# A change to a kernel

A Trainium2 kernel in raw Bass. Each change is traced through the code before it is run; then its result is given, and at the end why.

## The inputs

The reference program's inputs, by name, type and shape:

~~~text
L0_attn_x: float32 [32, 256, 128]
L0_attn_Wq: float32 [128, 128]
L0_attn_bq: float32 [128]
L0_attn_Wk: float32 [128, 128]
L0_attn_bk: float32 [128]
L0_attn_Wv: float32 [128, 128]
L0_attn_bv: float32 [128]
L0_attn_Wo: float32 [128, 128]
L0_attn_bo: float32 [128]
L0_ffn_w_router: float32 [128, 8]
L0_ffn_w1: float32 [8, 128, 256]
L0_ffn_w3: float32 [8, 128, 256]
L0_ffn_w2: float32 [8, 256, 128]
L0_ffn_sw1: float32 [128, 256]
L0_ffn_sw3: float32 [128, 256]
L0_ffn_sw2: float32 [256, 128]
~~~

## The kernel

This version passes the check below. Parts that the changes do not touch are left out, as marked.

~~~python
from contextlib import ExitStack
import concourse.bass as bass
from concourse import mybir
F32 = mybir.dt.float32
F32R = mybir.dt.float32r
BF16 = mybir.dt.bfloat16
U32 = mybir.dt.uint32
ALU = mybir.AluOpType
ACT = mybir.ActivationFunctionType
AX = mybir.AxisListType
P = 128
BANK = 512
NJ = 4
ROWS = P // NJ
EPS = 1e-5
MASKED = -3.0e38
def program(nc, x, wq, bq, wk, bk, wv, bv, wo, bo, w_router, w1, w3, w2, sw1, sw3, sw2, out):
    B, S, D = x.shape
    E, _, HID = w1.shape
    HD = 8
    H = D // HD
    NG = H // NJ
    SEQS = 2
    T = SEQS * S
    NT = T // P
    QT = S // P
    GROUPS = B // SEQS
    NE = E + 1
    NH = HID // P
    STEPS = NE * NH
    PAIRS = NG * SEQS * NJ // 2
    UNITS = SEQS * 3
    SLOTS = 4
    SCALE = float(HD) ** -0.5
    ONE = 3 * NJ * HD
    ROWS_M = 2 * NJ
    assert D == P and T == BANK and QT == 2 and NH == 2 and GROUPS % 2 == 0 and E == 8
    x_v = x.rearrange("(g s) (t p) d -> g p (s t) d", s=SEQS, p=P)
    out_v = out.rearrange("(g s) (t p) d -> g p (s t) d", s=SEQS, p=P)
    with ExitStack() as ctx:
        def sb(name, shape, dt=F32):
            return ctx.enter_context(nc.sbuf_tensor(name, shape, dt))
        def sem(name):
            return ctx.enter_context(nc.semaphore(name))
# ... lines 45 to 51 left out
        woT = sb("woT", [P, P])
        bqk = sb("bqk", [P, 2])
        bv_b, bo_b = sb("bv_b", [P, P]), sb("bo_b", [P, P])
        ident, identb = sb("ident", [P, P]), sb("identb", [P, P], BF16)
        causal = sb("causal", [P, 4, P], BF16)
        onecol = sb("onecol", [P, NJ])
        iota8 = sb("iota8", [P, E])
        minushalf = sb("minushalf", [P, NT])
# ... lines 60 to 67 left out
        qkhi = [sb(f"qkhi{i}", [P, T], F32R) for i in range(2)]
        qklo = [sb(f"qklo{i}", [P, T], F32R) for i in range(2)]
        qst = [sb(f"qst{i}", [P, NG, T], F32R) for i in range(2)]
        kbd = sb("kbd", [P, NJ, NG, T], F32R)
        va = [sb(f"va{i}", [P, NT, H, ROWS]) for i in range(2)]
        mx = sb("mx", [P, NG, NT, NJ])
        mcol = sb("mcol", [P, 2, NT, NJ, 2])
        pt = sb("pt", [P, SLOTS, 2, 3 * P])
        oT = sb("oT", [P, NG, T])
        rec, on = sb("rec", [P, NT, H]), sb("on", [P, NT, D])
        onT = sb("onT", [P, T])
# ... lines 79 to 90 left out
        A = [ctx.enter_context(nc.psum_tensor(f"A{i}", [P, 2, BANK], F32)) for i in range(2)]
        Y = [ctx.enter_context(nc.psum_tensor(f"Y{i}", [P, BANK], F32)) for i in range(2)]
        M = [ctx.enter_context(nc.psum_tensor(f"M{i}", [P, BANK], F32)) for i in range(2)]
        d_watt, d_w1, d_w3, d_w2, d_bias = sem("d_watt"), sem("d_w1"), sem("d_w3"), sem("d_w2"), sem("d_bias")
        c_ident, c_small, c_kzero = sem("c_ident"), sem("c_small"), sem("c_kzero")
# ... lines 96 to 99 left out
        waited = sem("waited")
# ... lines 101 to 105 left out
        var_done = sem("var_done")
        rstd_done = sem("rstd_done")
# ... lines 108 to 112 left out
        qk_full = sem("qk_full")
        qk_hi = sem("qk_hi")
        qk_split = sem("qk_split")
        qk_stacked = sem("qk_stacked")
# ... lines 117 to 119 left out
        routed = sem("routed")
        gap_exp = sem("gap_exp")
        qk_scores = sem("qk_scores")
        max_done = sem("max_done")
        m_split = sem("m_split")
        mT_full = sem("mT_full")
        m_rows = sem("m_rows")
# ... lines 127 to 135 left out
        onT_copied = sem("onT_copied")
# ... lines 137 to 142 left out
        STACKS = 16 * (3 + 3 * NJ)
        ROUTE = 2 * NT + 9
        YADDS = E * NT + 1
        PER_SLOT = 2
        EARLY = 2
        X_AT, V_AT, QK_AT = 2, 4, 7
        FIRST = 4
        SLOTS_G = UNITS // PER_SLOT
        MAX_SLOTS = NG * SLOTS_G + 2
        USES = [("xT", 0), ("vr", 0), ("vr", 1), ("qk", 0), ("qk", 1)]
        USES += [("oN", t) for t in range(NT)] + [("onT", 0)]
        FINISH = set(USES[5:])
        for slot in range(MAX_SLOTS):
# ... lines 156 to 160 left out
        assert len(USES) % 2 == 0
        def bank(use):
            return M[USES.index(use) % 2]
        def freed(use, n, group):
            at = USES.index(use)
            before = [k for k in range(at % 2, at, 2) if (group if USES[k] in FINISH else n) is not None]
            if before:
                kind, k = USES[before[-1]]
                base = n if (kind, k) not in FINISH else group
            elif group is None:
                return None
            else:
                kind, k = USES[len(USES) - 2 + at % 2]
                base = group
            done, each = {"xT": (xT_hi, 1), "qk": (qk_split, 2), "vr": (lg_copied, 2), "oN": (on_done, NT),
                          "onT": (onT_copied, 1), "scores": (max_done, NG * UNITS), "mT": (m_rows, NG)}[kind]
            return done, base * each + k + 1
        def bank_free(pe, use, n, group):
            wait = freed(use, n, group)
            if wait:
                pe.wait_ge(*wait)
        def over_groups(eng, step):
            step(0, None, 1)
            with eng.Fori(0, GROUPS // 2 - 1) as i:
                step(i * 2 + 1, i * 2, 0)
                step(i * 2 + 2, i * 2 + 1, 1)
            step(GROUPS - 1, GROUPS - 2, 0)
            step(None, GROUPS - 1, 1)
        def has_next(n):
            return n is not None and not (isinstance(n, int) and n == GROUPS - 1)
        def x_count(n, par):
            return None if n is None else 8 * n + (8 if par else 16)
        block = ctx.enter_context(nc.Block())
        @block.sync
        def _(sp):
            for s in stored:
                sp.sem_inc(s, 16)
            sp.dma_start(xin[0][:], x_v[0]).then_inc(x_in[0], 16)
            for n, w in enumerate((wq, wk, wv, wo)):
                sp.dma_start(wraw[:, n, :], w).then_inc(d_watt, 16)
            sp.dma_start(wvr[:, P:P + E], w_router).then_inc(d_watt, 16)
            for n, b in enumerate((bq, bk)):
                for j in range(NJ):
                    sp.dma_start(bqk[ROWS * j:ROWS * j + ROWS, n:n + 1],
                                 b[ROWS * j:ROWS * j + ROWS].rearrange("(g d) -> d g", d=HD),
                                 allow_slow_non_contiguous=True).then_inc(d_bias, 16)
            for b, t in ((bv, bv_b), (bo, bo_b)):
                sp.dma_start(t[:], b.partition_broadcast(P)).then_inc(d_bias, 16)
            for raw, w, sw, there in ((w1raw, w1, sw1, d_w1), (w3raw, w3, sw3, d_w3)):
                sp.dma_start(raw[:, 0:E, :], w.rearrange("e d h -> d e h")).then_inc(there, 16)
                sp.dma_start(raw[:, E, :], sw).then_inc(there, 16)
            sp.dma_start(xin[1][:], x_v[1]).then_inc(x_in[1], 16)
            def stack_q(n, par):
                sp.wait_ge(qk_split, 2 * n + 1)
                for r, part in enumerate((qkhi[0], qkhi[0], qklo[0])):
                    sp.dma_start(qst[par][NJ * HD * r:NJ * HD * (r + 1)].bitcast(F32), part[:].bitcast(F32))\
                      .then_inc(qk_stacked, 16)
            def stack_k(n, group):
                sp.wait_ge(qk_split, 2 * n + 2)
                sp.sem_inc(waited)
                if group is None:
                    sp.wait_ge(c_kzero, 1 + NJ)
                else:
                    sp.wait_ge(kq_scores, PAIRS * (group + 1))
                for r, part in enumerate((qkhi[1], qklo[1], qkhi[1])):
                    for j in range(NJ):
                        at = HD * (NJ * r + j)
                        sp.dma_start(kbd[at:at + HD, j].bitcast(F32), part[ROWS * j:ROWS * (j + 1), :].bitcast(F32))\
                          .then_inc(qk_stacked, 16)
            def step(n, group, par):
                if group is None:
                    stack_q(n, 1 - par)
                    stack_k(n, group)
                    sp.wait_ge(wexp_split, 2)
                    for e in range(E):
                        sp.dma_start(w2s[:, e], w2[e].rearrange("(a p) d -> p a d", p=P)).then_inc(d_w2, 16)
                    sp.dma_start(w2s[:, E], sw2.rearrange("(a p) d -> p a d", p=P)).then_inc(d_w2, 16)
                    return
                if has_next(n):
                    sp.wait_ge(xn_done, NT * (group + 1))
                    sp.wait_ge(xres_done, group + 1)
                    sp.dma_start(xin[par][:], x_v[bass.ds(n + 1, 1)].rearrange("o p t d -> (o p) t d"))\
                      .then_inc(x_in[par], 16)
                if n is not None:
                    stack_q(n, 1 - par)
                    stack_k(n, group)
                sp.wait_ge(y_added, 1 + YADDS * (group + 1))
                sp.dma_start(out_v[bass.ds(group, 1)].rearrange("o p t d -> (o p) t d"), res[par][:])\
                  .then_inc(stored[par], 16)
            over_groups(sp, step)
            for s in stored:
                sp.wait_ge(s, 16 + 16 * GROUPS // 2)
        @block.gpsimd
        def _(pool):
            nc.gpsimd.memset(ident[:], 0.0).then_inc(c_ident, 1)
            nc.gpsimd.memset(identb[:], 0.0).then_inc(c_small, 1)
            nc.gpsimd.memset(causal[:], 0.0).then_inc(c_small, 1)
            pool.wait_ge(c_ident, 1)
            nc.gpsimd.affine_select(out=ident[:], in_=ident[:], compare_op=ALU.not_equal, fill=1.0, base=0,
                                    pattern=[[-1, P]], channel_multiplier=1).then_inc(c_ident, 1)
            nc.gpsimd.memset(minushalf[:], -0.5).then_inc(c_small, 1)
            pool.wait_ge(c_small, 3)
            nc.gpsimd.affine_select(out=identb[:], in_=identb[:], compare_op=ALU.not_equal, fill=1.0, base=0,
                                    pattern=[[-1, P]], channel_multiplier=1).then_inc(c_small, 1)
            nc.gpsimd.affine_select(out=causal[:], in_=causal[:], compare_op=ALU.is_ge, fill=MASKED, base=0,
                                    pattern=[[0, 4], [-1, P]], channel_multiplier=1).then_inc(c_small, 1)
            nc.gpsimd.iota(iota8[:], pattern=[[1, E]], base=0, channel_multiplier=0,
                           allow_small_or_imprecise_dtypes=True).then_inc(c_small, 1)
            def xres_of(n, par, count):
                pool.wait_ge(x_in[par], count)
                nc.gpsimd.tensor_tensor(xres[par][:], xin[par][:],
                                        bo_b[:].unsqueeze(1).broadcast_to([P, NT, D]), ALU.add).then_inc(xres_done, 1)
            def inverse_deviation(n):
                pool.wait_ge(var_done, n + 1)
                nc.gpsimd.tensor_tensor(rstd[:], vareps[:], minushalf[:], ALU.pow).then_inc(rstd_done, 1)
            def mask(group, p):
                pool.wait_ge(exp_done, PAIRS * group + p + 1)
                pool.sem_inc(waited)
                diag = pt[:, p % SLOTS, :, 0:2 * P]
                nc.gpsimd.affine_select(out=diag, in_=diag, compare_op=ALU.is_ge, fill=0.0, base=0,
                                        pattern=[[0, 2], [0, 2], [1, P]], channel_multiplier=-1).then_inc(p_masked, 1)
            def step(n, group, par):
                count = x_count(n, 1 - par)
                if group is None:
                    inverse_deviation(n)
                    nc.gpsimd.memset(kbd[0:ONE].bitcast(F32), 0.0).then_inc(c_kzero, 1)
                    pool.wait_ge(d_bias, 16 * (2 * NJ + 2))
                    xres_of(n, 1 - par, count)
                    inverse_deviation(n + 1)
                    return
                for p in range(PAIRS):
                    mask(group, p)
                if n is not None:
                    xres_of(n, 1 - par, count)
                if has_next(n):
                    inverse_deviation(n + 1)
            over_groups(pool, step)
        @block.scalar
        def _(act):
            def split_x(n, par):
                act.wait_ge(xT_copied, n + 1)
                nc.scalar.activation(xThi[par][:], bank(("xT", 0))[:], ACT.Copy).then_inc(xT_hi, 1)
            def exp_pair(group, p):
                act.wait_ge(kq_scores, PAIRS * group + p + 1)
                nc.scalar.activation(pt[:, p % SLOTS], A[p % 2][:, :, 0:3 * P], ACT.Exp, scale=SCALE)\
                  .then_inc(exp_done, 1)
            def rows_of_max(n, par, g):
                act.wait_ge(mT_full, NG * n + g + 1)
                nc.scalar.activation(qst[par][ONE:ONE + ROWS_M, g, :], bank(("mT", g))[0:ROWS_M, :],
                                     ACT.Copy).then_inc(m_rows, 1)
            def hi_of_qk(n):
                for o in range(2):
                    act.wait_ge(qk_full, 2 * n + o + 1)
                    if o == 0 and not (isinstance(n, int) and n == 0):
                        act.wait_ge(qk_stacked, STACKS * n)
                    nc.scalar.activation(qkhi[o][:], bank(("qk", o))[:], ACT.Identity,
                                         bias=bqk[:, o:o + 1]).then_inc(qk_hi, 1)
            def step(n, group, par):
                if group is None:
                    act.wait_ge(c_onecol, 1)
                    for j in range(NJ):
                        nc.scalar.activation(kbd[ONE:ONE + ROWS_M, j].rearrange("p g t -> p (g t)"),
                                             onecol[ONE:ONE + ROWS_M, j:j + 1].broadcast_to([ROWS_M, NG * T]),
                                             ACT.Copy).then_inc(c_kzero, 1)
                    act.wait_ge(wT_copied, 2)
                    nc.scalar.activation(wqkhi[:], wqk[:], ACT.Copy).then_inc(wqk_hi, 1)
                    split_x(n, 1 - par)
                    act.wait_ge(d_bias, 16 * (2 * NJ + 2))
                    hi_of_qk(n)
                    for hi, raw, there in ((w1hi, w1raw, d_w1), (w3hi, w3raw, d_w3)):
                        act.wait_ge(there, 32)
                        nc.scalar.activation(hi[:], raw, ACT.Copy).then_inc(wexp_hi, 1)
                    for g in range(NG):
                        rows_of_max(n, 1 - par, g)
                    for p in range(EARLY):
                        exp_pair(n, p)
                    return
                for p in range(EARLY, PAIRS):
                    exp_pair(group, p)
                    if p == EARLY:
                        act.wait_ge(routed, ROUTE * group + 2 * NT + 2)
                        nc.scalar.activation(expgap[:], gap[:], ACT.Exp).then_inc(gap_exp, 1)
                    if p == X_AT and n is not None:
                        split_x(n, 1 - par)
                    if p == QK_AT + 1 and n is not None:
                        hi_of_qk(n)
                    if p % 4 == 2 and p > 4:
                        copy_o(act, group, p // 4 - 1)
                for s in range(STEPS):
                    act.wait_ge(h1_full, STEPS * group + s + 1)
                    nc.scalar.activation(act1[s % 2][:], A[s % 2][:, 0, :], ACT.Silu).then_inc(silu_done, 1)
                    if s == 0:
                        copy_o(act, group, NG - 1)
                    if s == 3:
                        act.wait_ge(onT_full, group + 1)
                        nc.scalar.activation(onT[:], bank(("onT", 0))[:], ACT.Copy).then_inc(onT_copied, 1)
                    g, k = divmod(s - FIRST, SLOTS_G)
                    if n is not None and g > 0 and k == 1:
                        rows_of_max(n, 1 - par, g - 1)
                if n is not None:
                    for p in range(EARLY):
                        exp_pair(n, p)
            def copy_o(act, group, g):
                act.wait_ge(o_full, NG * group + g + 1)
                nc.scalar.activation(oT[:, g, :], Y[g % 2][:], ACT.Copy).then_inc(o_copied, 1)
            over_groups(act, step)
        @block.vector
        def _(dve):
# ... lines 369 to 380 left out
            def value_padding():
                for i in range(2):
                    nc.vector.memset(va[i][:], 0.0).then_inc(c_va, 1)
                dve.wait_ge(c_va, 2)
                for i in range(2):
                    nc.vector.memset(va[i][:, :, :, HD:HD + 1], 1.0).then_inc(c_va, 1)
            def one_columns():
                dve.wait_ge(c_ident, 2)
                nc.vector.tensor_reduce(onecol[:], ident[:, ONE:ONE + ROWS_M].rearrange("p (j r) -> p j r", r=2),
                                        AX.X, ALU.add).then_inc(c_onecol, 1)
            def norm_stats(n, par, count):
                dve.wait_ge(x_in[par], count)
                for t in range(NT):
                    nc.vector.bn_stats(stats[:, t, :], xin[par][:, t, :]).then_inc(stats_done, 1)
                dve.wait_ge(stats_done, NT * (n + 1))
                dve.sem_inc(waited)
                for t in range(NT):
                    nc.vector.bn_aggr(mv[:, t, :], stats[:, t, :]).then_inc(mv_done, 1)
                dve.wait_ge(mv_done, NT * (n + 1))
                nc.vector.tensor_scalar(vareps[:], mv[:, :, 1], EPS, None, ALU.add).then_inc(var_done, 1)
            def norm_apply(n, par):
                dve.wait_ge(rstd_done, n + 1)
                for t in range(NT):
                    nc.vector.tensor_scalar(xn[:, t, :], xin[par][:, t, :], mv[:, t, 0:1], rstd[:, t:t + 1],
                                            ALU.subtract, ALU.mult).then_inc(xn_done, 1)
            def copy_x(n, par):
                dve.wait_ge(xT_full, n + 1)
                nc.vector.tensor_copy(xT[par][:], bank(("xT", 0))[:]).then_inc(xT_copied, 1)
            def lo_of_x(n, par):
                dve.wait_ge(xT_hi, n + 1)
                nc.vector.tensor_tensor(xTlo[par][:], xT[par][:], xThi[par][:].bitcast(F32),
                                        ALU.subtract).then_inc(xT_split, 1)
            def lo_of_qk(n, o):
                dve.wait_ge(qk_hi, 2 * n + o + 1)
                nc.vector.scalar_tensor_tensor(out=qklo[o][:], in0=bank(("qk", o))[:], scalar=bqk[:, o:o + 1],
                                               in1=qkhi[o][:].bitcast(F32), op0=ALU.add, op1=ALU.subtract)\
                  .then_inc(qk_split, 1)
            def copy_v(n, par, k):
                dve.wait_ge(vr_full, 2 * n + k + 1)
                src = bank(("vr", k))[:, 0:2 * (P + E)].rearrange("p (t c) -> p t c", t=2)
                for t in range(2):
                    last = nc.vector.tensor_tensor(va[par][:, 2 * k + t, :, 0:HD],
                                                   src[:, t, 0:P].rearrange("p (h d) -> p h d", d=HD),
                                                   bv_b[:].rearrange("p (h d) -> p h d", d=HD), ALU.add)
                last.then_inc(v_copied, 1)
                nc.vector.tensor_copy(lg[par][:, 2 * k:2 * k + 2, :], src[:, :, P:P + E]).then_inc(lg_copied, 1)
# ... lines 427 to 458 left out
            def row_maxima(n, k):
                b, u = divmod(k % UNITS, 3)
                g = k // UNITS
                src = bank(("scores", k))
                dve.wait_ge(qk_scores, UNITS * NG * n + k + 1)
                if u == 0:
                    o, i = mx[:, g, QT * b, :], src[:].rearrange("p (j k) -> p j k", j=NJ)
                else:
                    o, i = mx[:, g, QT * b + 1, 2 * u - 2:2 * u], src[:].rearrange("p (j k) -> p j k", j=2)
                nc.vector.reduce_max(o, i, AX.X).then_inc(max_done, 1)
            def split_max(n, g):
                hi, lo = mcol[:, g % 2, :, :, 0], mcol[:, g % 2, :, :, 1]
                dve.wait_ge(max_done, UNITS * (NG * n + g + 1))
                nc.vector.tensor_scalar(hi.bitcast(F32R), mx[:, g], -1.0, None, ALU.mult).then_inc(m_split, 1)
                dve.wait_ge(m_split, 2 * (NG * n + g) + 1)
                nc.vector.scalar_tensor_tensor(out=lo.bitcast(F32R), in0=mx[:, g], scalar=-1.0, in1=hi, op0=ALU.mult,
                                               op1=ALU.subtract).then_inc(m_split, 1)
            def maxima(n, slot):
                g, k = divmod(slot, SLOTS_G)
                if g < NG:
                    for u in range(PER_SLOT):
                        row_maxima(n, PER_SLOT * slot + u)
                    if k == SLOTS_G - 1:
                        split_max(n, g)
            def normalise(group, t):
                src = bank(("oN", t))[:].rearrange("p (g j r) -> p g j r", g=NG, r=ROWS)
                dve.wait_ge(oN_full, NT * group + t + 1)
                r = rec[:, t, :].rearrange("p (g j) -> p g j", j=NJ)
                nc.vector.reciprocal(r, src[:, :, :, HD]).then_inc(rec_done, 1)
                dve.wait_ge(rec_done, NT * group + t + 1)
                nc.vector.tensor_tensor(on[:, t, :].rearrange("p (j g d) -> p g j d", g=NG, d=HD), src[:, :, :, 0:HD],
                                        r.unsqueeze(3).broadcast_to([P, NG, NJ, HD]), ALU.mult).then_inc(on_done, 1)
            def hidden(group, s):
                dve.wait_ge(h3_full, STEPS * group + s + 1)
                dve.wait_ge(silu_done, STEPS * group + s + 1)
                nc.vector.tensor_tensor(hid[s // NH % 2][:, s % NH, :], act1[s % 2][:], A[s % 2][:, 1, :],
                                        ALU.mult).then_inc(hid_done, 1)
            def add_expert(group, par, e):
                dve.wait_ge(y_full, NE * group + e + 1)
                if e == 0:
                    dve.wait_ge(xres_done, group + 1)
                if e < E:
                    for t in range(NT):
                        if e > 0:
                            dve.wait_ge(y_added, 1 + YADDS * group + NT * (e - 1) + t + 1)
                        before = xres[par] if e == 0 else acc
                        nc.vector.scalar_tensor_tensor(out=acc[:, t, :], in0=Y[e % 2][:, t * D:(t + 1) * D],
                                                       scalar=cw[:, t, e:e + 1], in1=before[:, t, :],
                                                       op0=ALU.mult, op1=ALU.add).then_inc(y_added, 1)
                else:
                    dve.wait_ge(y_added, 1 + YADDS * group + NT * E)
                    dve.wait_ge(stored[par], 16 + 8 * group - (8 if par else 0))
                    nc.vector.tensor_tensor(res[par][:], acc[:], Y[e % 2][:].rearrange("p (t d) -> p t d", d=D),
                                            ALU.add).then_inc(y_added, 1)
            def step(n, group, par):
                count = x_count(n, 1 - par)
                if group is None:
                    one_columns()
                    norm_stats(n, 1 - par, count)
                    attention_weights()
                    norm_apply(n, 1 - par)
                    value_padding()
                else:
                    route_top(group, par)
                if n is not None:
                    copy_x(n, 1 - par)
                if group is not None:
                    route_gates(group)
                if n is not None:
                    lo_of_x(n, 1 - par)
                    if group is None:
                        dve.wait_ge(d_bias, 16 * (2 * NJ + 2))
                    copy_v(n, 1 - par, 0)
                    copy_v(n, 1 - par, 1)
                    lo_of_qk(n, 0)
                    lo_of_qk(n, 1)
                if group is None:
                    for k, (lo, raw, hi) in enumerate(((w1lo, w1raw, w1hi), (w3lo, w3raw, w3hi))):
                        dve.wait_ge(wexp_hi, k + 1)
                        nc.vector.tensor_tensor(lo[:], raw, hi[:].bitcast(F32), ALU.subtract).then_inc(wexp_split, 1)
                    for slot in range(MAX_SLOTS):
                        maxima(n, slot)
                    norm_stats(n + 1, par, 16)
                    norm_apply(n + 1, par)
                    return
                for e in range(NE):
                    for hh in range(NH):
                        s = NH * e + hh
                        hidden(group, s)
                        if s in (1, 2):
                            normalise(group, 2 * s - 2)
                            normalise(group, 2 * s - 1)
                        if n is not None and 0 <= s - FIRST < MAX_SLOTS:
                            maxima(n, s - FIRST)
                    if e > 0:
                        add_expert(group, par, e - 1)
                if has_next(n):
                    norm_stats(n + 1, par, x_count(n + 1, par))
                add_expert(group, par, NE - 1)
                if has_next(n):
                    norm_apply(n + 1, par)
            over_groups(dve, step)
        @block.tensor
        def _(pe):
            pe.wait_ge(c_ident, 2)
            pe.wait_ge(d_watt, 16 * 5)
            for k in range(4):
                last = nc.tensor.transpose(A[0][:, 0, k * P:(k + 1) * P], wraw[:, k, :], ident[:])
            last.then_inc(wT_ready, 1)
            def three(o, hi, lo, xhi, xlo):
                nc.tensor.matmul(o, hi, xhi, start=True, stop=False)
                nc.tensor.matmul(o, hi, xlo, start=False, stop=False)
                return nc.tensor.matmul(o, lo, xhi, start=False, stop=True)
            def transpose_x(n, group):
                bank_free(pe, ("xT", 0), n, group)
                pe.wait_ge(xn_done, NT * (n + 1))
                for t in range(NT):
                    last = nc.tensor.transpose(bank(("xT", 0))[:, t * P:(t + 1) * P], xn[:, t, :], ident[:])
                last.then_inc(xT_full, 1)
            def project_qk(n, group, par):
                pe.wait_ge(xT_split, n + 1)
                for o in range(2):
                    bank_free(pe, ("qk", o), n, group)
                    three(bank(("qk", o))[:], wqkhi[:, o, :], wqklo[:, o, :], xThi[par][:], xTlo[par][:])\
                        .then_inc(qk_full, 1)
            def project_v(n, group, par):
                pe.wait_ge(xT_copied, n + 1)
                for k in range(2):
                    bank_free(pe, ("vr", k), n, group)
                    for t in range(2):
                        last = nc.tensor.matmul(bank(("vr", k))[:, t * (P + E):(t + 1) * (P + E)],
                                                xT[par][:, (2 * k + t) * P:(2 * k + t + 1) * P], wvr[:],
                                                start=True, stop=True)
                    last.then_inc(vr_full, 1)
            def scores(n, group, par, k):
                g = k // UNITS
                b, u = divmod(k % UNITS, 3)
                if k == 0:
                    pe.wait_ge(qk_stacked, STACKS * (n + 1))
                o = bank(("scores", k))
                bank_free(pe, ("scores", k), n, group)
                at = b * S + (P if u else 0)
                q, keys = qst[par][0:ONE, g, at:at + P], kbd[0:ONE, :, g]
                if u == 0:
                    nc.tensor.matmul(o[:].rearrange("p (j k) -> p j k", j=NJ), q, keys[:, :, at:at + P],
                                     start=True, stop=False)
                    last = nc.tensor.matmul(o[:].rearrange("p (j k) -> p j k", j=NJ), identb[:], causal[:],
                                            start=False, stop=True)
                else:
                    nc.tensor.matmul(o[:].rearrange("p (j k) -> p j k", j=2), q,
                                     keys[:, 2 * u - 2:2 * u, b * S:(b + 1) * S], start=True, stop=False)
                    last = nc.tensor.matmul(o[:].rearrange("p (j k) -> p j k", j=2)[:, :, P:2 * P], identb[:],
                                            causal[:, 0:2, :], start=False, stop=True)
                last.then_inc(qk_scores, 1)
            def transpose_max(n, group, g):
                bank_free(pe, ("mT", g), n, group)
                pe.wait_ge(m_split, 2 * (NG * n + g + 1))
                for t in range(NT):
                    last = nc.tensor.transpose(bank(("mT", g))[0:ROWS_M, t * P:(t + 1) * P],
                                               mcol[:, g % 2, t].rearrange("p j r -> p (j r)"), ident[:])
                last.then_inc(mT_full, 1)
            def prepare_maxima(n, group, par, slot):
                g, k = divmod(slot, SLOTS_G)
                if g > 0 and k == 1:
                    transpose_max(n, group, g - 1)
                if g < NG:
                    for u in range(PER_SLOT):
                        scores(n, group, par, PER_SLOT * slot + u)
            def of_pair(p):
                g, r = divmod(p, SEQS * 2)
                return g, r // 2, (r % 2) * 2
            def pair_scores(group, par, p):
                g, b, j0 = of_pair(p)
                if p < 2 and not (isinstance(group, int) and group == 0):
                    pe.wait_ge(hid_done, STEPS * group + p)
                if p % 4 == 0:
                    pe.wait_ge(m_rows, NG * group + g + 1)
                if p >= 2:
                    pe.wait_ge(exp_done, PAIRS * group + p - 1)
# ... lines 638 to 645 left out
            def pair_output(group, par, p):
                g, b, j0 = of_pair(p)
                if p == 0:
                    pe.wait_ge(v_copied, 2 * (group + 1))
                    pe.wait_ge(y_added, 1 + YADDS * group)
                if p % 4 == 0 and g >= 2:
                    pe.wait_ge(o_copied, NG * group + g - 1)
                pe.wait_ge(p_masked, PAIRS * group + p + 1)
                for a in range(2):
                    j = j0 + a
                    o = Y[g % 2][ROWS * j:ROWS * (j + 1), b * S:(b + 1) * S]
                    h = NG * j + g
                    pr = pt[:, p % SLOTS, a, :].rearrange("p (c q) -> p c q", q=P)
                    nc.tensor.matmul(o.rearrange("p (c q) -> p c q", q=P), va[par][:, QT * b, h, :], pr[:, 0:3:2],
                                     start=True, stop=False)
                    last = nc.tensor.matmul(o[:, P:2 * P], va[par][:, QT * b + 1, h, :], pr[:, 1],
                                            start=False, stop=True)
                if p % 4 == 3:
                    last.then_inc(o_full, 1)
            def up(group, par, s):
                e, hh = divmod(s, NH)
                if s < 2:
                    pe.wait_ge(exp_done, PAIRS * (group + 1) - 1 + s)
                else:
                    pe.wait_ge(hid_done, STEPS * group + s)
                c = slice(hh * P, (hh + 1) * P)
                three(A[s % 2][:, 0, :], w1hi[:, e, c], w1lo[:, e, c], xThi[par][:], xTlo[par][:])\
                    .then_inc(h1_full, 1)
                three(A[s % 2][:, 1, :], w3hi[:, e, c], w3lo[:, e, c], xThi[par][:], xTlo[par][:])\
                    .then_inc(h3_full, 1)
            def down(group, e):
                if e < 2:
                    pe.wait_ge(o_copied, NG * (group + 1) - 1 + e)
                else:
                    pe.wait_ge(y_added, 1 + YADDS * group + NT * (e - 1))
                pe.wait_ge(hid_done, 1 + STEPS * group + NH * (e + 1))
                if e == NE - 1:
                    pe.wait_ge(onT_copied, group + 1)
                for t in range(NT):
                    o, c = Y[e % 2][:, t * D:(t + 1) * D], slice(t * P, (t + 1) * P)
                    for hh in range(NH):
                        last = nc.tensor.matmul(o, hid[e % 2][:, hh, c], w2s[:, e, hh, :], start=(hh == 0),
                                                stop=(hh == NH - 1 and e < NE - 1))
                    if e == NE - 1:
                        last = nc.tensor.matmul(o, onT[:, c], woT[:], start=False, stop=True)
                last.then_inc(y_full, 1)
            def attention_rows(n, group, t):
                bank_free(pe, ("oN", t), n, group)
                if t == 0:
                    pe.wait_ge(o_copied, NG * (group + 1))
                for g in range(NG):
                    last = nc.tensor.transpose(bank(("oN", t))[:, g * P:(g + 1) * P], oT[:, g, t * P:(t + 1) * P],
                                               ident[:])
                last.then_inc(oN_full, 1)
            def attention_columns(n, group):
                bank_free(pe, ("onT", 0), n, group)
                pe.wait_ge(on_done, NT * (group + 1))
                for t in range(NT):
                    last = nc.tensor.transpose(bank(("onT", 0))[:, t * P:(t + 1) * P], on[:, t, :], ident[:])
                last.then_inc(onT_full, 1)
            def step(n, group, par):
                if group is None:
                    transpose_x(n, group)
                    pe.wait_ge(wT_copied, 4)
                    project_v(n, group, 1 - par)
                    pe.wait_ge(wqk_split, 1)
                    project_qk(n, group, 1 - par)
                    pe.wait_ge(c_small, 6)
                    for slot in range(MAX_SLOTS):
                        prepare_maxima(n, group, 1 - par, slot)
                    pe.wait_ge(wexp_split, 2)
                    pe.wait_ge(d_w2, 16 * NE)
                    pe.wait_ge(c_va, 4)
                    for p in range(EARLY):
                        pair_scores(n, 1 - par, p)
                    return
                lag = 3
                for p in range(EARLY, PAIRS + lag):
                    if p < PAIRS:
                        pair_scores(group, par, p)
                    if n is not None:
                        if p == X_AT:
                            transpose_x(n, group)
                        if p == V_AT:
                            project_v(n, group, 1 - par)
                        if p == QK_AT:
                            project_qk(n, group, 1 - par)
                    if p == PAIRS + lag - 2:
                        up(group, par, 0)
                    if p >= lag:
                        pair_output(group, par, p - lag)
                for e in range(NE):
                    for hh in range(NH):
                        s = NH * e + hh
                        if s > 0:
                            up(group, par, s)
                        if s in (1, 2):
                            attention_rows(n, group, 2 * s - 2)
                            attention_rows(n, group, 2 * s - 1)
                        if s == 3:
                            attention_columns(n, group)
                        if n is not None and 0 <= s - FIRST < MAX_SLOTS:
                            prepare_maxima(n, group, 1 - par, s - FIRST)
                    if e > 0:
                        down(group, e - 1)
                if n is not None:
                    for p in range(EARLY):
                        pair_scores(n, 1 - par, p)
                down(group, NE - 1)
            over_groups(pe, step)
_INS = ["L0_attn_x", "L0_attn_Wq", "L0_attn_bq", "L0_attn_Wk", "L0_attn_bk", "L0_attn_Wv", "L0_attn_bv", "L0_attn_Wo",
        "L0_attn_bo", "L0_ffn_w_router", "L0_ffn_w1", "L0_ffn_w3", "L0_ffn_w2", "L0_ffn_sw1", "L0_ffn_sw3",
        "L0_ffn_sw2"]
def kernel(**inputs):
# ... lines 760 to 764 left out
    for name in _INS:
        a = _np.ascontiguousarray(inputs[name])
        arrays[f"in_{name}"] = a
        args.append(nc.dram_tensor(f"in_{name}", a.shape, mybir.dt.from_np(a.dtype), kind="ExternalInput").ap())
    shape = arrays["in_L0_attn_x"].shape
    args.append(nc.dram_tensor("out_0", shape, F32, kind="ExternalOutput").ap())
# ... lines 771 to 774 left out
~~~

## The check

Each version is built for the chip and then run in the instruction-level simulator with its race detector on. The run must end, and the outputs must be finite and agree with the reference within bounds. A version can fail by a data race, a semaphore race, a deadlock, NaN or inf, wrong values, a read of memory that it has not written, or a refusal by the build. The simulator fills memory that was never written with NaN and refuses most reads of bytes that still belong to an earlier tile.

## Change 1, to the kernel above

~~~diff
--- before.py
+++ after.py
@@ -3,7 +3,6 @@
 from concourse import mybir
 F32 = mybir.dt.float32
 F32R = mybir.dt.float32r
-BF16 = mybir.dt.bfloat16
 U32 = mybir.dt.uint32
 ALU = mybir.AluOpType
 ACT = mybir.ActivationFunctionType
@@ -31,6 +30,7 @@
     PAIRS = NG * SEQS * NJ // 2
     UNITS = SEQS * 3
     SLOTS = 4
+    RING = 4
     SCALE = float(HD) ** -0.5
     ONE = 3 * NJ * HD
     ROWS_M = 2 * NJ
@@ -52,8 +52,7 @@
         woT = sb("woT", [P, P])
         bqk = sb("bqk", [P, 2])
         bv_b, bo_b = sb("bv_b", [P, P]), sb("bo_b", [P, P])
-        ident, identb = sb("ident", [P, P]), sb("identb", [P, P], BF16)
-        causal = sb("causal", [P, 4, P], BF16)
+        ident = sb("ident", [P, P])
         onecol = sb("onecol", [P, NJ])
         iota8 = sb("iota8", [P, E])
         minushalf = sb("minushalf", [P, NT])
@@ -70,6 +69,7 @@
         qst = [sb(f"qst{i}", [P, NG, T], F32R) for i in range(2)]
         kbd = sb("kbd", [P, NJ, NG, T], F32R)
         va = [sb(f"va{i}", [P, NT, H, ROWS]) for i in range(2)]
+        sc = sb("sc", [P, RING, BANK])
         mx = sb("mx", [P, NG, NT, NJ])
         mcol = sb("mcol", [P, 2, NT, NJ, 2])
         pt = sb("pt", [P, SLOTS, 2, 3 * P])
@@ -120,6 +120,8 @@
         routed = sem("routed")
         gap_exp = sem("gap_exp")
         qk_scores = sem("qk_scores")
+        sc_copied = sem("sc_copied")
+        sc_masked = sem("sc_masked")
         max_done = sem("max_done")
         m_split = sem("m_split")
         mT_full = sem("mT_full")
@@ -173,7 +175,7 @@
                 kind, k = USES[len(USES) - 2 + at % 2]
                 base = group
             done, each = {"xT": (xT_hi, 1), "qk": (qk_split, 2), "vr": (lg_copied, 2), "oN": (on_done, NT),
-                          "onT": (onT_copied, 1), "scores": (max_done, NG * UNITS), "mT": (m_rows, NG)}[kind]
+                          "onT": (onT_copied, 1), "scores": (sc_copied, NG * UNITS), "mT": (m_rows, NG)}[kind]
             return done, base * each + k + 1
         def bank_free(pe, use, n, group):
             wait = freed(use, n, group)
@@ -253,17 +255,10 @@
         @block.gpsimd
         def _(pool):
             nc.gpsimd.memset(ident[:], 0.0).then_inc(c_ident, 1)
-            nc.gpsimd.memset(identb[:], 0.0).then_inc(c_small, 1)
-            nc.gpsimd.memset(causal[:], 0.0).then_inc(c_small, 1)
             pool.wait_ge(c_ident, 1)
             nc.gpsimd.affine_select(out=ident[:], in_=ident[:], compare_op=ALU.not_equal, fill=1.0, base=0,
                                     pattern=[[-1, P]], channel_multiplier=1).then_inc(c_ident, 1)
             nc.gpsimd.memset(minushalf[:], -0.5).then_inc(c_small, 1)
-            pool.wait_ge(c_small, 3)
-            nc.gpsimd.affine_select(out=identb[:], in_=identb[:], compare_op=ALU.not_equal, fill=1.0, base=0,
-                                    pattern=[[-1, P]], channel_multiplier=1).then_inc(c_small, 1)
-            nc.gpsimd.affine_select(out=causal[:], in_=causal[:], compare_op=ALU.is_ge, fill=MASKED, base=0,
-                                    pattern=[[0, 4], [-1, P]], channel_multiplier=1).then_inc(c_small, 1)
             nc.gpsimd.iota(iota8[:], pattern=[[1, E]], base=0, channel_multiplier=0,
                            allow_small_or_imprecise_dtypes=True).then_inc(c_small, 1)
             def xres_of(n, par, count):
@@ -273,6 +268,16 @@
             def inverse_deviation(n):
                 pool.wait_ge(var_done, n + 1)
                 nc.gpsimd.tensor_tensor(rstd[:], vareps[:], minushalf[:], ALU.pow).then_inc(rstd_done, 1)
+            def mask_scores(n, k):
+                pool.wait_ge(sc_copied, NG * UNITS * n + k + 1)
+                pool.sem_inc(waited)
+                if k % 3 == 0:
+                    diag = sc[:, k % RING].rearrange("p (j k) -> p j k", j=NJ)
+                else:
+                    diag = sc[:, k % RING].rearrange("p (j k) -> p j k", j=2)[:, :, P:2 * P]
+                nc.gpsimd.affine_select(out=diag, in_=diag, compare_op=ALU.is_ge, fill=MASKED, base=0,
+                                        pattern=[[0, 2 if k % 3 else NJ], [-1, P]],
+                                        channel_multiplier=1).then_inc(sc_masked, 1)
             def mask(group, p):
                 pool.wait_ge(exp_done, PAIRS * group + p + 1)
                 pool.sem_inc(waited)
@@ -286,12 +291,16 @@
                     nc.gpsimd.memset(kbd[0:ONE].bitcast(F32), 0.0).then_inc(c_kzero, 1)
                     pool.wait_ge(d_bias, 16 * (2 * NJ + 2))
                     xres_of(n, 1 - par, count)
+                    for k in range(NG * UNITS):
+                        mask_scores(n, k)
                     inverse_deviation(n + 1)
                     return
                 for p in range(PAIRS):
                     mask(group, p)
                 if n is not None:
                     xres_of(n, 1 - par, count)
+                    for k in range(NG * UNITS):
+                        mask_scores(n, k)
                 if has_next(n):
                     inverse_deviation(n + 1)
             over_groups(pool, step)
@@ -308,13 +317,22 @@
                 act.wait_ge(mT_full, NG * n + g + 1)
                 nc.scalar.activation(qst[par][ONE:ONE + ROWS_M, g, :], bank(("mT", g))[0:ROWS_M, :],
                                      ACT.Copy).then_inc(m_rows, 1)
-            def hi_of_qk(n):
-                for o in range(2):
-                    act.wait_ge(qk_full, 2 * n + o + 1)
-                    if o == 0 and not (isinstance(n, int) and n == 0):
-                        act.wait_ge(qk_stacked, STACKS * n)
-                    nc.scalar.activation(qkhi[o][:], bank(("qk", o))[:], ACT.Identity,
-                                         bias=bqk[:, o:o + 1]).then_inc(qk_hi, 1)
+            def hi_of_qk(n, o):
+                act.wait_ge(qk_full, 2 * n + o + 1)
+                if o == 0 and not (isinstance(n, int) and n == 0):
+                    act.wait_ge(qk_stacked, STACKS * n)
+                nc.scalar.activation(qkhi[o][:], bank(("qk", o))[:], ACT.Identity,
+                                     bias=bqk[:, o:o + 1]).then_inc(qk_hi, 1)
+            def copy_scores(n, par, slot):
+                g, r = divmod(slot, SLOTS_G)
+                if g > 0 and r == 1:
+                    rows_of_max(n, par, g - 1)
+                if g < NG:
+                    for k in range(PER_SLOT * slot, PER_SLOT * (slot + 1)):
+                        act.wait_ge(qk_scores, NG * UNITS * n + k + 1)
+                        if k >= RING:
+                            act.wait_ge(max_done, NG * UNITS * n + k + 1 - RING)
+                        nc.scalar.activation(sc[:, k % RING], bank(("scores", k))[:], ACT.Copy).then_inc(sc_copied, 1)
             def step(n, group, par):
                 if group is None:
                     act.wait_ge(c_onecol, 1)
@@ -326,12 +344,13 @@
                     nc.scalar.activation(wqkhi[:], wqk[:], ACT.Copy).then_inc(wqk_hi, 1)
                     split_x(n, 1 - par)
                     act.wait_ge(d_bias, 16 * (2 * NJ + 2))
-                    hi_of_qk(n)
+                    hi_of_qk(n, 0)
+                    hi_of_qk(n, 1)
                     for hi, raw, there in ((w1hi, w1raw, d_w1), (w3hi, w3raw, d_w3)):
                         act.wait_ge(there, 32)
                         nc.scalar.activation(hi[:], raw, ACT.Copy).then_inc(wexp_hi, 1)
-                    for g in range(NG):
-                        rows_of_max(n, 1 - par, g)
+                    for slot in range(MAX_SLOTS):
+                        copy_scores(n, 1 - par, slot)
                     for p in range(EARLY):
                         exp_pair(n, p)
                     return
@@ -342,8 +361,8 @@
                         nc.scalar.activation(expgap[:], gap[:], ACT.Exp).then_inc(gap_exp, 1)
                     if p == X_AT and n is not None:
                         split_x(n, 1 - par)
-                    if p == QK_AT + 1 and n is not None:
-                        hi_of_qk(n)
+                    if p in (QK_AT + 1, QK_AT + 3) and n is not None:
+                        hi_of_qk(n, (p - QK_AT) // 2)
                     if p % 4 == 2 and p > 4:
                         copy_o(act, group, p // 4 - 1)
                 for s in range(STEPS):
@@ -354,9 +373,8 @@
                     if s == 3:
                         act.wait_ge(onT_full, group + 1)
                         nc.scalar.activation(onT[:], bank(("onT", 0))[:], ACT.Copy).then_inc(onT_copied, 1)
-                    g, k = divmod(s - FIRST, SLOTS_G)
-                    if n is not None and g > 0 and k == 1:
-                        rows_of_max(n, 1 - par, g - 1)
+                    if n is not None and s >= FIRST:
+                        copy_scores(n, 1 - par, s - FIRST)
                 if n is not None:
                     for p in range(EARLY):
                         exp_pair(n, p)
@@ -459,12 +477,12 @@
             def row_maxima(n, k):
                 b, u = divmod(k % UNITS, 3)
                 g = k // UNITS
-                src = bank(("scores", k))
-                dve.wait_ge(qk_scores, UNITS * NG * n + k + 1)
+                src = sc[:, k % RING]
+                dve.wait_ge(sc_masked, UNITS * NG * n + k + 1)
                 if u == 0:
-                    o, i = mx[:, g, QT * b, :], src[:].rearrange("p (j k) -> p j k", j=NJ)
+                    o, i = mx[:, g, QT * b, :], src.rearrange("p (j k) -> p j k", j=NJ)
                 else:
-                    o, i = mx[:, g, QT * b + 1, 2 * u - 2:2 * u], src[:].rearrange("p (j k) -> p j k", j=2)
+                    o, i = mx[:, g, QT * b + 1, 2 * u - 2:2 * u], src.rearrange("p (j k) -> p j k", j=2)
                 nc.vector.reduce_max(o, i, AX.X).then_inc(max_done, 1)
             def split_max(n, g):
                 hi, lo = mcol[:, g % 2, :, :, 0], mcol[:, g % 2, :, :, 1]
@@ -537,7 +555,8 @@
                         dve.wait_ge(wexp_hi, k + 1)
                         nc.vector.tensor_tensor(lo[:], raw, hi[:].bitcast(F32), ALU.subtract).then_inc(wexp_split, 1)
                     for slot in range(MAX_SLOTS):
-                        maxima(n, slot)
+                        if slot > 0:
+                            maxima(n, slot - 1)
                     norm_stats(n + 1, par, 16)
                     norm_apply(n + 1, par)
                     return
@@ -548,15 +567,15 @@
                         if s in (1, 2):
                             normalise(group, 2 * s - 2)
                             normalise(group, 2 * s - 1)
-                        if n is not None and 0 <= s - FIRST < MAX_SLOTS:
-                            maxima(n, s - FIRST)
+                        if n is not None and s > FIRST:
+                            maxima(n, s - FIRST - 1)
+                        if s == STEPS - 3 and has_next(n):
+                            norm_stats(n + 1, par, x_count(n + 1, par))
                     if e > 0:
                         add_expert(group, par, e - 1)
                 if has_next(n):
-                    norm_stats(n + 1, par, x_count(n + 1, par))
+                    norm_apply(n + 1, par)
                 add_expert(group, par, NE - 1)
-                if has_next(n):
-                    norm_apply(n + 1, par)
             over_groups(dve, step)
         @block.tensor
         def _(pe):
@@ -600,15 +619,11 @@
                 at = b * S + (P if u else 0)
                 q, keys = qst[par][0:ONE, g, at:at + P], kbd[0:ONE, :, g]
                 if u == 0:
-                    nc.tensor.matmul(o[:].rearrange("p (j k) -> p j k", j=NJ), q, keys[:, :, at:at + P],
-                                     start=True, stop=False)
-                    last = nc.tensor.matmul(o[:].rearrange("p (j k) -> p j k", j=NJ), identb[:], causal[:],
-                                            start=False, stop=True)
+                    last = nc.tensor.matmul(o[:].rearrange("p (j k) -> p j k", j=NJ), q, keys[:, :, at:at + P],
+                                            start=True, stop=True)
                 else:
-                    nc.tensor.matmul(o[:].rearrange("p (j k) -> p j k", j=2), q,
-                                     keys[:, 2 * u - 2:2 * u, b * S:(b + 1) * S], start=True, stop=False)
-                    last = nc.tensor.matmul(o[:].rearrange("p (j k) -> p j k", j=2)[:, :, P:2 * P], identb[:],
-                                            causal[:, 0:2, :], start=False, stop=True)
+                    last = nc.tensor.matmul(o[:].rearrange("p (j k) -> p j k", j=2), q,
+                                            keys[:, 2 * u - 2:2 * u, b * S:(b + 1) * S], start=True, stop=True)
                 last.then_inc(qk_scores, 1)
             def transpose_max(n, group, g):
                 bank_free(pe, ("mT", g), n, group)
@@ -618,12 +633,13 @@
                                                mcol[:, g % 2, t].rearrange("p j r -> p (j r)"), ident[:])
                 last.then_inc(mT_full, 1)
             def prepare_maxima(n, group, par, slot):
+                if slot < NG * SLOTS_G:
+                    for k in range(PER_SLOT * slot, PER_SLOT * (slot + 1)):
+                        scores(n, group, par, k)
+            def prepare_rows(n, group, slot):
                 g, k = divmod(slot, SLOTS_G)
                 if g > 0 and k == 1:
                     transpose_max(n, group, g - 1)
-                if g < NG:
-                    for u in range(PER_SLOT):
-                        scores(n, group, par, PER_SLOT * slot + u)
             def of_pair(p):
                 g, r = divmod(p, SEQS * 2)
                 return g, r // 2, (r % 2) * 2
@@ -662,7 +678,7 @@
                                             start=False, stop=True)
                 if p % 4 == 3:
                     last.then_inc(o_full, 1)
-            def up(group, par, s):
+            def up(n, group, par, s):
                 e, hh = divmod(s, NH)
                 if s < 2:
                     pe.wait_ge(exp_done, PAIRS * (group + 1) - 1 + s)
@@ -671,6 +687,8 @@
                 c = slice(hh * P, (hh + 1) * P)
                 three(A[s % 2][:, 0, :], w1hi[:, e, c], w1lo[:, e, c], xThi[par][:], xTlo[par][:])\
                     .then_inc(h1_full, 1)
+                if n is not None and s >= FIRST:
+                    prepare_rows(n, group, s - FIRST)
                 three(A[s % 2][:, 1, :], w3hi[:, e, c], w3lo[:, e, c], xThi[par][:], xTlo[par][:])\
                     .then_inc(h3_full, 1)
             def down(group, e):
@@ -710,8 +728,8 @@
                     project_v(n, group, 1 - par)
                     pe.wait_ge(wqk_split, 1)
                     project_qk(n, group, 1 - par)
-                    pe.wait_ge(c_small, 6)
                     for slot in range(MAX_SLOTS):
+                        prepare_rows(n, group, slot)
                         prepare_maxima(n, group, 1 - par, slot)
                     pe.wait_ge(wexp_split, 2)
                     pe.wait_ge(d_w2, 16 * NE)
@@ -731,20 +749,20 @@
                         if p == QK_AT:
                             project_qk(n, group, 1 - par)
                     if p == PAIRS + lag - 2:
-                        up(group, par, 0)
+                        up(n, group, par, 0)
                     if p >= lag:
                         pair_output(group, par, p - lag)
                 for e in range(NE):
                     for hh in range(NH):
                         s = NH * e + hh
                         if s > 0:
-                            up(group, par, s)
+                            up(n, group, par, s)
                         if s in (1, 2):
                             attention_rows(n, group, 2 * s - 2)
                             attention_rows(n, group, 2 * s - 1)
                         if s == 3:
                             attention_columns(n, group)
-                        if n is not None and 0 <= s - FIRST < MAX_SLOTS:
+                        if n is not None and s >= FIRST:
                             prepare_maxima(n, group, 1 - par, s - FIRST)
                     if e > 0:
                         down(group, e - 1)
~~~

### Trace

1. The diff, in order.
- Constants: `BF16` goes, `RING = 4` arrives.
- SBUF: `identb` (256 B) and `causal` (1 KiB) per partition go; `sc` [P, 4, 512] fp32 (8 KiB) arrives.
- Semaphores: `sc_copied` and `sc_masked` are new.
- `freed`: "scores" now waits on `sc_copied` instead of `max_done`.
- Pool set-up: two memsets, two `affine_select`s and `pool.wait_ge(c_small, 3)` go. `mask_scores` is added on `sc`.
- ACT: `hi_of_qk(n, o)` is split over p = 8 and 10; `copy_scores` moves M banks into `sc`.
- DVE: `row_maxima` reads `sc`, one slot later; `norm_stats` moves to s = 15, `norm_apply` before the last `add_expert`.
- PE: the mask matmuls and `pe.wait_ge(c_small, 6)` go; `transpose_max` moves into `up`.

2. Sizes: D = 128 and HD = 8 give H = 16, NG = 4, PAIRS = 16. UNITS = 6 gives 24 score units, SLOTS_G = 3, MAX_SLOTS = 14, STEPS = 18. `s - FIRST` reaches 13, so dropping `< MAX_SLOTS` changes nothing. DVE runs slots 0 to 12 and every unit lies in slots 0 to 11.

3. M bank order. `USES` has 10 printed entries; lines 156-160 are left out, but 24 scores and 4 mT give 38, which is even. The old `prepare_maxima` issued mT before scores in a slot. The new calls keep that order: `prepare_rows` inside `up(s)`, then `prepare_maxima` after it. A scores bank is now read by ACT only, and `sc_copied` counts 24 per group, so `base * each + k + 1` names the copy that empties it.

4. Ring of four: can ACT overwrite a unit not yet reduced? At k = 4, n = 0 it waits `max_done >= 1`, unit 0. At k = 23 it waits 20, unit 19. At k = 0 of the next group no ring wait is made. Before it, `rows_of_max(n, par, 3)` waited `mT_full`, PE waited `m_split` for g = 3, and DVE incremented that after all 24 `max_done`. The slots are free.

5. Mask arithmetic and operands. `k % 3` equals `u`, as 6 is a multiple of 3. For u = 0 the view has four 128-column heads; otherwise columns 128 to 255 of two heads. `channel_multiplier=1` with step -1 keeps key <= query, the same triangle as before. Pool touches SBUF only and ACT reads PSUM, so the engines are legal. A single matmul per unit with `start=True, stop=True` writes the whole bank read.

6. Deadlock in the main step? At s = 8 (slot 4), `up` issues `h1_full`, then `transpose_max(0)` waits `m_split` from `maxima` slot 2, which DVE runs at s = 7. That needs `h3_full` for s = 7 (issued), ACT copies at s = 6 and Pool masks. Pool reaches them after the group's 16 pair masks and `xres_of`. ACT at s = 8 does `silu`, then `rows_of_max(0)`, then copies units 8 and 9, waiting `max_done` for units 4 and 5, also slot 2. The h3 matmuls follow in PE order with nothing waiting backward.
At slot 11 (s = 15) ACT copies 22 and 23; DVE reduces them at s = 16. PE's mT for g = 3 is at slot 13, s = 17. The chain ends.

7. Warm-up: PE slots alternate with ACT `copy_scores`, Pool and DVE `maxima(slot - 1)`. Slot 4 needs only slot 2's maxima. Pool finishes 24 masks before `inverse_deviation(1)`; DVE's `norm_stats(n + 1)` comes after its maxima, so no cycle appears.

8. `norm_stats` at s = 15 writes `stats`, `mv`, `vareps`. `norm_apply(n)` ended in the previous step, and the earlier `rstd_done` wait covers Pool's read of `vareps`. SP's load does not depend on this step's end. `norm_apply(n + 1)` overwrites `xn`; PE's `transpose_x(n)` at p = 2 was consumed by `copy_x`, waiting on `xT_full`. Ordered.

9. `hi_of_qk` at p = 8 and 10 gives o = 0 and 1. `project_qk` at p = 7 for o = 1 waits on `lg_copied` of the earlier use of M[0], not on ACT's o = 0. The STACKS wait at o = 0 covers both `qkhi` buffers. It closes.

10. Waits in the removed Pool block. Before: `memset(identb)` 1, `memset(causal)` 2, `memset(minushalf[:], -0.5).then_inc(c_small, 1)` 3, then `pool.wait_ge(c_small, 3)`. That wait covered `minushalf` too. After: `minushalf` 1, `iota` 2, and no printed wait on `c_small` remains on any engine.

11. Who orders `minushalf` before its read? `inverse_deviation(0)` does `pool.wait_ge(var_done, n + 1)` and then reads `minushalf` in `ALU.pow`. `var_done` comes from DVE's `norm_stats`. Before it, DVE waited `c_ident >= 2` in `one_columns`, `x_in`, `stats_done` and `mv_done`. The second `c_ident` increment belongs to the `affine_select` issued before the `minushalf` memset, so it says nothing about the memset's completion. `x_in` comes from SP, which waits on nothing of Pool before that load. No semaphore path joins the write to the read.

12. Does Pool's queue order suffice? The Trainium skill's GPSIMD page says completion gates only what waits on an instruction's semaphore and does not hold back the next Pool instruction; each core does proceed in order over its own 16 partitions. Both accesses here are on the same partitions per core, with `iota` between, so silicon staleness is unlikely. A detector that orders accesses by semaphores sees no edge, though. The kernel itself treats such pairs as needing one: `pool.wait_ge(c_ident, 1)` stands between the `ident` memset and its `affine_select`, also the same partitions, and DVE waits on its own `mv_done`, `rec_done` and `m_split`.

13. `iota8`: its consumer lies in `route_top` or `route_gates`, left out. PE's former wait for 6 could have carried the order to DVE through `qk_scores`; that route has gone, and later Pool increments would carry it only if completion in order is credited. An unseen wait above 2 would hang, but nothing printed shows one.

14. Space: growth is 8 KiB less 1.25 KiB, 6.75 KiB per partition. The total cannot be formed since lines 45-51, 60-67 and 79-90 are left out. A refusal is possible but unsupported.

15. Weighing. The ring, bank order, masks and new PE/ACT/DVE/Pool order close. What stands is the `minushalf` read after write on Pool, left with no semaphore since `wait_ge(c_small, 3)` went. It occurs at the start of every run, before any new work. The forecast is a data race reported there; the doubt is whether the detector credits Pool's own queue order, in which case the version probably passes.

Verdict before the run: it fails with a data race (chance of passing: 36 in 100).

### Result

The version failed with a data race.

~~~text
RaceCondition: Single-core race (core 0)
READ(minushalf) without proper synchronization with prior op WRITE(minushalf) which is Pool instruction #8, but this READ is only synchronized with Pool instructions through #7.
Prior Instruction I-243 :  PL Memset out=[dt.float32@minushalf_set:[[4, 128], [1, 4]]] mode=Const constant=3204448256  update:S[c_small]++1
Current Instruction I-246 :  PL TensorTensor wait:S[var_done]>=1 out=[dt.float32@rstd_set:[[4, 128], [1, 4]]] in=[dt.float32@vareps_set:[[4, 128], [1, 4]], dt.float32@minushalf_set:[[4, 128], [1, 4]]] op=AluOpType.pow  update:S[rstd_done]++1
Prior Instruction Traceback:
  File
~~~

## Trying a fix

Steps 10 and 11 found it: Pool I-246 reads `minushalf` after waiting only `var_done`, and the detector credits Pool through #7, not memset #8 (I-243). A wait on `c_small` for 2, after `iota`, restores the edge and also covers `iota8`.

~~~diff
--- before.py
+++ after.py
@@ -262,4 +262,5 @@
             nc.gpsimd.iota(iota8[:], pattern=[[1, E]], base=0, channel_multiplier=0,
                            allow_small_or_imprecise_dtypes=True).then_inc(c_small, 1)
+            pool.wait_ge(c_small, 2)
             def xres_of(n, par, count):
                 pool.wait_ge(x_in[par], count)
~~~

Only the `minushalf` memset and `iota` still increment `c_small` in printed lines, so a count of 2 is reached and covers both. Pool's `rstd_done` then carries that order to DVE, which waits for it in `norm_apply` before any routing. The ring, the bank order and the moved `norm_stats` recount cleanly. What remains is a fault hidden behind this early race, or a left-out wait that still expects a `c_small` count above 2, which would hang. Chance of passing: 82 in 100.

The patched version passed the check.

The run confirms that waiting for both printed `c_small` increments removes the reported race and that no second fault or hang hid behind it; the patched version was not run on a chip. The patch cures the fault with a real semaphore edge and keeps the whole change. It gives up Pool going on before the `iota` completes; a wait for 1 was not tried. Whether `iota8` had lost its order rests on left-out lines.

## Why change 1 failed

The deciding rule, shown by the message for this pair, is that the checker wants a covering wait or an explicit drain between a write and a later read of the same bytes, even when both are on Pool's queue. Before the change, `pool.wait_ge(c_small, 3)`, written for `identb` and `causal`, counted the `minushalf` memset as well and gave it that edge.

On a chip (not run) only the checker objects: both instructions start at partition 0 on the same partitions, so each core reads what it wrote. The Trainium skill's GPSIMD page warns of partitions that a different core wrote.

The trace in hindsight. The forecast was right. Steps 10 to 12 decided it: they counted the increments left on `c_small`, found that `c_ident` 2 stops short of the memset, and saw that queue order gives the detector no edge.

Step 13 on `iota8` rested on the left-out consumer of that tile. The pass makes its fear of an unseen wait above 2 unlikely, since the patched version still raises `c_small` only twice in print. Whether `iota8` was a second race in the failing version stays open; the wait for 2 covers the `iota` as well. Step 14's space doubt is settled for the build by the pass, and step 15's doubt about the detector by the message. Step 3 rested partly on left-out lines 156-160.

To carry over. When a change removes a wait, list every increment that the wait counted and check that each other write among them is still ordered before its reader by a wait or an explicit drain, even on the same Pool queue.
